# A change to a kernel

A Trainium2 kernel in raw Bass for eight cores. Each change is traced through the code before it is run; then its result is given, and at the end why.

## The inputs

The reference program's inputs, by name, type and shape, before any split over the cores:

~~~text
x: float32 [16, 128, 256]
ctx_2048: float32 [16, 128, 256]
mask_BxS2_bk0: bool [16, 128]
L0_attn_ln_g: float32 [256]
L0_attn_ln_b: float32 [256]
L0_attn_Wq: float32 [256, 256]
L0_attn_bq: float32 [256]
L0_attn_Wk: float32 [256, 256]
L0_attn_bk: float32 [256]
L0_attn_Wv: float32 [256, 256]
L0_attn_bv: float32 [256]
L0_attn_Wo: float32 [256, 256]
L0_attn_bo: float32 [256]
L0_xattn_norm_w: float32 [256]
L0_xattn_wq: float32 [256, 256]
L0_xattn_wk: float32 [256, 256]
L0_xattn_wv: float32 [256, 256]
L0_xattn_wo: float32 [256, 256]
L0_xattn_wg: float32 [256, 256]
L0_ffn_gate_w: float32 [8, 256]
L0_ffn_wd: float32 [8, 64, 256]
L0_ffn_bd: float32 [8, 64]
L0_ffn_wu: float32 [8, 256, 64]
L0_ffn_bu: float32 [8, 256]
L0_ffn_ws_d: float32 [64, 256]
L0_ffn_bs_d: float32 [64]
L0_ffn_ws_u: float32 [256, 64]
L0_ffn_bs_u: float32 [256]
~~~

## The kernel

This version passes the check below. Parts that the changes do not touch are left out, as marked.

~~~python
import concourse.bass as bass
from concourse import mybir
from contextlib import ExitStack
F32 = mybir.dt.float32
BF16 = mybir.dt.bfloat16
U8 = mybir.dt.uint8
ALU = mybir.AluOpType
ACT = mybir.ActivationFunctionType
AX = mybir.AxisListType
CORES = 8
BATCH = 16
NB = BATCH // CORES
P = 128
D = 256
KC = D // P
NH = 16
DH = D // NH
NR = 4
NJ = 2
HJ = NH // NJ
HP = HJ // 2
NE = 8
BD = 64
EC = NE * BD // P
HALF = KC * P
SCALE = DH ** -0.5
BIG = -1.0e30
EPS_LN = 1e-5
EPS_RMS = 1e-6
EPS_R = EPS_LN * EPS_RMS / (1.0 + EPS_RMS)
def decoder_layer(nc, x, ctx_in, mask_rows_in, mask_cols_in, cols_in, rows_in, wa_in, wo_a_in, wb_in, wdn_in,
                  wup_in, wsu_in, bsd_in, out):
    es = ExitStack()
    with es:
        def sb(name, shape, dt=F32):
            return es.enter_context(nc.sbuf_tensor(name, shape, dt))
        def sem(name):
            return es.enter_context(nc.semaphore(name))
        def each(name, shape, dt=F32):
            return [sb(f"{name}{b}", shape, dt) for b in range(NB)]
        def sems(names):
            return [[sem(f"{n}{b}") for b in range(NB)] for n in names.split()]
        identf = sb("identf", [P, P])
        identb = sb("identb", [P, P], BF16)
        ones = sb("ones", [P, P])
        warm_bf = sb("warm_bf", [P, P], BF16)
        neg_half = sb("neg_half", [P, 2])
        causal = sb("causal", [P, P], BF16)
        later = sb("later", [P, P], BF16)
        drop = sb("drop", [P, P], BF16)
        head_of = sb("head_of", [P, HP])
        head_row = sb("head_row", [P, HP, P], BF16)
        parity = sb("parity", [P, 2])
        wa = sb("wa", [P, 3, KC, D])
        wo_a = sb("wo_a", [P, KC, D])
        wb = sb("wb", [P, 5, KC, D])
        wdn = sb("wdn", [P, KC, NE * BD + BD + NE])
        wup = sb("wup", [P, EC, D])
        wsu = sb("wsu", [P, D])
        vecs = sb("vecs", [P, 5 * KC + EC])
        g_col, b_col, nw_col = (vecs[:, i * KC:(i + 1) * KC] for i in range(3))
        bq_col, bk_col = (vecs[:, i * KC:(i + 1) * KC] for i in range(3, 5))
        bd_col = vecs[:, 5 * KC:]
        nw_rms = sb("nw_rms", [P, KC])
        bsd_col = sb("bsd_col", [BD, 1])
        row_bc = sb("row_bc", [P, 3, D])
        mask_u8 = sb("mask_u8", [P, NB, P], U8)
        maskc_u8 = sb("maskc_u8", [P, NB], U8)
        mask_f = sb("mask_f", [P, NB, P])
        mask_any = sb("mask_any", [P, NB])
        none_valid = sb("none_valid", [P, NB])
        valid = sb("valid", [P, NB])
        counted = sb("counted", [P, NB])
        key_bias = sb("key_bias", [P, NB])
        mask_bf = sb("mask_bf", [P, NB, P], BF16)
        x_in, xn, x_bo = (each(n, [P, D]) for n in ("x_in", "xn", "x_bo"))
        c_t = sb("c_t", [P, NB, KC, P])
        t1, t2, t3 = (each(n, [P, KC, P]) for n in ("t1_", "t2_", "t3_"))
        q_a, q_b = (each(n, [P, KC, 2, P]) for n in ("q_a", "q_b"))
        k_a, k_b = (each(n, [P, KC, P]) for n in ("k_a", "k_b"))
        v_a, v_b = (each(n, [P, NH // 2, 3, DH]) for n in ("v_a", "v_b"))
        den_a = sb("den_a", [P, 3, DH])
        den_b = each("den_b", [P, 3, DH])
        nm = each("nm", [P, NR, 32], BF16)
        nmt = each("nmt", [P, P], BF16)
        e = each("e", [P, NR, KC, 2, P])
        rec = each("rec", [P, HALF])
        o_t = each("o_t", [P, KC, P])
        y_b, z_b, gate, x1, xr, x2, x2_b, o_out = (each(n, [P, D]) for n in (
            "y_b", "z_b", "gate", "x1_", "xr", "x2_", "x2_b", "o_out"))
        parts = sb("parts", [P, 4, NB, 12])
        mv_x, mv_a, mv_r, mv_b, mv_c = (each(n, [P, 2]) for n in ("mv_x", "mv_a", "mv_r", "mv_b", "mv_c"))
        rs_x, rs_a, rs_r, rs_b, rs_c = (each(n, [P, 1]) for n in ("rs_x", "rs_a", "rs_r", "rs_b", "rs_c"))
        warm = sb("warm", [P, 1])
        lg, top8, is_above, is_second, count, taken, chosen, share, comb = (
            each(n, [P, NE]) for n in "lg top8 is_above is_second count taken chosen share comb".split())
        middle, above = (each(n, [P, 1]) for n in ("middle", "above"))
        h, hc = (each(n, [P, EC, P]) for n in ("h", "hc"))
        hs = each("hs", [P, P])
        S = es.enter_context(nc.psum_tensor("S", [P, NR, KC, 2, P], F32))
        GA, GB = ([es.enter_context(nc.psum_tensor(f"{n}{b}", [P, 512], F32)) for b in range(NB)] for n in ("GA", "GB"))
        (vec_ld, mask_ld, c_ld, wq_ld, wk_ld, wv_ld, woa_ld, rows_ld, wkv_ld, wqg_ld, wob_ld, wdn_ld, wup_ld,
         wsu_ld, bsd_ld) = (sem(n) for n in "vec_ld mask_ld c_ld wq_ld wk_ld wv_ld woa_ld rows_ld wkv_ld wqg_ld "
                            "wob_ld wdn_ld wup_ld wsu_ld bsd_ld".split())
        x_ld, = sems("x_ld")
        out_st = sem("out_st")
        (warm_ok, fill_ok, ident_ok, pattern_ok, head_ok, rows_ok, keys_ok) = (
            sem(n) for n in "warm_ok fill_ok ident_ok pattern_ok head_ok rows_ok keys_ok".split())
        (max_mm, nm_ok, mt_mm, mt_sb, s_mm, e_ok, sum_mm, att_mm, o_ok, wo_mm) = sems(
            "max_mm nm_ok mt_mm mt_sb s_mm e_ok sum_mm att_mm o_ok wo_mm")
        (vex_ok, rsx_ok, xn_ok, xbo_ok, t1_mm, t1_sb, qa_mm, qa_sb, ka_mm, ka_sb, va_mm, vr_sb, va_sb, em_ok, ver_ok,
         rsr_ok, vea_ok, rsa_ok, rec_ok, xr_ok, x1_ok) = sems(
             "vex_ok rsx_ok xn_ok xbo_ok t1_mm t1_sb qa_mm qa_sb ka_mm ka_sb va_mm vr_sb va_sb em_ok ver_ok "
             "rsr_ok vea_ok rsa_ok rec_ok xr_ok x1_ok")
        (kb_mm, kb_sb, vb_mm, vb_sb, den_ok, t2_mm, t2_sb, qb_mm, qb_sb, gate_mm, gate_ok, veb_ok, rsb_ok, x2_ok,
         x2b_ok) = sems("kb_mm kb_sb vb_mm vb_sb den_ok t2_mm t2_sb qb_mm qb_sb gate_mm gate_ok veb_ok rsb_ok x2_ok x2b_ok")
        (t3_mm, t3_sb, lg_mm, lg_sb, mid_ok, share_ok, h_mm, h_ok, hs_mm, hs_ok, comb_ok, ct_mm, ct_sb, ce_mm, hc_ok,
         up_mm, vec_ok, rsc_ok, out_ok) = sems(
             "t3_mm t3_sb lg_mm lg_sb mid_ok share_ok h_mm h_ok hs_mm hs_ok comb_ok ct_mm ct_sb ce_mm hc_ok "
             "up_mm vec_ok rsc_ok out_ok")
        def job(n, j):
            return n * NJ + j + 1
        def chunks(t):
            return t.rearrange("p (c t) -> p c t", c=KC)
        def bank(r):
            return S[:, r, :, :, :].rearrange("p c a k -> p (c a k)")
        def up_bank(b):
            return (GA[0], bank(3))[b][:, 0:D]
        def spread_bank(b):
            return (GB[0], bank(1))[b]
        def turned(b):
            return GB[b][:, 0:P // 2].bitcast(BF16)
        def flat(t):
            return t.rearrange("p c t -> p (c t)")
        def pairs(t):
            return t.rearrange("p (h a d) -> p h a d", a=2, d=DH)
        block = es.enter_context(nc.Block())
        @block.sync
        def _(sp):
            def load(dst, src, loaded):
                sp.dma_start(dst, src).then_inc(loaded, 16)
            load(x_in[0][:, :], x[0], x_ld[0])
            load(wa[:, 0], wa_in[:, 0], wq_ld)
            load(x_in[1][:, :], x[1], x_ld[1])
            load(wa[:, 1], wa_in[:, 1], wk_ld)
            load(wa[:, 2], wa_in[:, 2], wv_ld)
            load(c_t[:, :, :, :], ctx_in, c_ld)
            load(wb[:, 2:4], wb_in[:, 2:4], wkv_ld)
            load(mask_u8[:, :, :].rearrange("p b k -> p (b k)"), mask_rows_in.to_broadcast([P, NB * P]), mask_ld)
            load(maskc_u8[:, :], mask_cols_in, mask_ld)
            load(wo_a[:, :, :], wo_a_in, woa_ld)
            load(row_bc[:, :, :].rearrange("p a n -> p (a n)"), rows_in.to_broadcast([P, 3 * D]), rows_ld)
            load(wb[:, 0:2], wb_in[:, 0:2], wqg_ld)
            load(wb[:, 4], wb_in[:, 4], wob_ld)
            load(wdn[:, :, :], wdn_in, wdn_ld)
            load(bsd_col[:, :], bsd_in, bsd_ld)
            load(wup[:, :, :], wup_in, wup_ld)
            load(wsu[:, :], wsu_in, wsu_ld)
            for b in range(NB):
                sp.wait_ge(out_ok[b], 1)
                sp.dma_start(out[b], o_out[b][:, :]).then_inc(out_st, 16)
            sp.wait_ge(out_st, 16 * NB)
        @block.gpsimd
        def _(pool):
            gp = nc.gpsimd
            def rstd(b, mv, rs, ve_ok, rs_ok):
                pool.wait_ge(ve_ok[b], 1)
                gp.tensor_tensor(rs[b][:, :], mv[b][:, 1:2], neg_half[:, 0:1], ALU.pow).then_inc(rs_ok[b], 1)
            def residual_a(b):
                if b == 0:
                    pool.wait_ge(rows_ld, 16)
                pool.wait_ge(xn_ok[b], 1)
                gp.tensor_tensor(x_bo[b][:, :], x_in[b][:, :], row_bc[:, 0, :], ALU.add).then_inc(xbo_ok[b], 1)
            def residual_c(b):
                pool.wait_ge(x2_ok[b], 1)
                gp.tensor_tensor(x2_b[b][:, :], x2[b][:, :], row_bc[:, 1, :], ALU.add).then_inc(x2b_ok[b], 1)
            def counted_keys(b):
                if b == 0:
                    pool.wait_ge(keys_ok, 1)
                gp.tensor_tensor(den_b[b][:, 0::2, :], den_a[:, 0::2, :],
                                 counted[:, b:b + 1].unsqueeze(1).to_broadcast([P, 2, DH]), ALU.mult).then_inc(den_ok[b], 1)
            def value_bias(b):
                if b == 0:
                    pool.wait_ge(rows_ld, 16)
                pool.wait_ge(vr_sb[b], 1)
                gp.tensor_tensor(v_a[b][:, :, 0::2, :], v_a[b][:, :, 0::2, :], pairs(row_bc[:, 2, :]), ALU.add).then_inc(va_sb[b], 1)
            def drop_later_keys(b):
                pool.wait_ge(e_ok[b], job(0, 0))
                weights = e[b][:, 0:2, :, :, :].rearrange("p r c a q -> p (r c a) q")
                gp.affine_select(out=weights, in_=weights, compare_op=ALU.is_ge, fill=0.0, base=0, pattern=[[0, HJ], [1, P]],
                                 channel_multiplier=-1).then_inc(em_ok[b], 1)
            gp.memset(identf[:, :], 0.0)
            gp.memset(identb[:, :], 0.0).then_inc(ident_ok, 1)
            pool.wait_ge(ident_ok, 1)
            for ident in (identf, identb):
                last = gp.affine_select(out=ident[:, :], in_=ident[:, :], compare_op=ALU.not_equal, fill=1.0,
                                        base=0, pattern=[[-1, P]], channel_multiplier=1)
            last.then_inc(ident_ok, 1)
            gp.memset(causal[:, :], 0.0)
            gp.memset(later[:, :], 0.0).then_inc(pattern_ok, 1)
            for b in range(NB):
                gp.memset(v_a[b][:, :, 1, :], 0.0)
                gp.memset(v_b[b][:, :, 1, :], 0.0)
                gp.memset(den_b[b][:, 1, :], 0.0).then_inc(den_ok[b], 1)
            pool.wait_ge(pattern_ok, 1)
            gp.affine_select(out=causal[:, :], in_=causal[:, :], compare_op=ALU.is_ge, fill=BIG,
                             base=0, pattern=[[-1, P]], channel_multiplier=1)
            gp.affine_select(out=later[:, :], in_=later[:, :], compare_op=ALU.is_ge, fill=BIG,
                             base=0, pattern=[[1, P]], channel_multiplier=-1).then_inc(pattern_ok, 1)
            pool.wait_ge(fill_ok, 1)
            rstd(0, mv_x, rs_x, vex_ok, rsx_ok)
            rstd(1, mv_x, rs_x, vex_ok, rsx_ok)
# ... lines 213 to 219 left out
            rstd(0, mv_a, rs_a, vea_ok, rsa_ok)
            drop_later_keys(1)
            rstd(1, mv_r, rs_r, ver_ok, rsr_ok)
            rstd(1, mv_a, rs_a, vea_ok, rsa_ok)
            counted_keys(1)
            rstd(0, mv_b, rs_b, veb_ok, rsb_ok)
            residual_c(0)
            rstd(1, mv_b, rs_b, veb_ok, rsb_ok)
            residual_c(1)
            rstd(0, mv_c, rs_c, vec_ok, rsc_ok)
            rstd(1, mv_c, rs_c, vec_ok, rsc_ok)
        @block.scalar
        def _(act):
            ac = nc.scalar
            act.dma_start(vecs[:, :], cols_in).then_inc(vec_ld, 16)
            act.wait_ge(fill_ok, 1)
            ac.activation(warm[:, :], neg_half[:, 0:1], ACT.Exp)
            act.wait_ge(head_ok, 1)
            ac.activation(head_row[:, :, :], head_of[:, :].unsqueeze(2).to_broadcast([P, HP, P]), ACT.Copy).then_inc(rows_ok, 1)
            act.wait_ge(vec_ld, 16)
            def normed_a(b):
                act.wait_ge(t1_mm[b], 1)
                ac.activation(t1[b][:, 0, :], GA[b][:, 0:P], ACT.Identity, scale=g_col[:, 0:1],
                              bias=b_col[:, 0:1]).then_inc(t1_sb[b], 1)
            def keys_a(b):
                act.wait_ge(ka_mm[b], 1)
                for c in range(KC):
                    last = ac.activation(k_a[b][:, c, :], GA[b][:, c * P:(c + 1) * P], ACT.Identity, bias=bk_col[:, c:c + 1])
                last.then_inc(ka_sb[b], 1)
            def values_a(b):
                act.wait_ge(va_mm[b], 1)
                ac.activation(v_a[b][:, :, 0::2, :], pairs(GA[b][:, 0:D]), ACT.Copy).then_inc(vr_sb[b], 1)
            def values_b(b):
                if b == 0:
                    act.wait_ge(keys_ok, 1)
                act.wait_ge(vb_mm[b], 1)
                ac.activation(v_b[b][:, :, 0::2, :], pairs(GA[b][:, 0:D]), ACT.Copy,
                              scale=valid[:, b:b + 1]).then_inc(vb_sb[b], 1)
            def keys_b(b):
                act.wait_ge(kb_mm[b], 1)
                ac.activation(flat(k_b[b][:, :, :]), GA[b][:, 0:HALF], ACT.Copy).then_inc(kb_sb[b], 1)
            def turned_maxima(n, b):
                act.wait_ge(mt_mm[b], n + 1)
                ac.activation(nmt[b][:, :], turned(b), ACT.Copy).then_inc(mt_sb[b], 1)
            def weights(n, b, j):
                act.wait_ge(s_mm[b], n + 1)
                ac.activation(e[b][:, 2 * j:2 * j + 2, :, :, :].rearrange("p r c a q -> p (r c a q)"),
                              S[:, 2 * j:2 * j + 2, :, :, :].rearrange("p r c a q -> p (r c a q)"), ACT.Exp,
                              scale=SCALE, bias=(0.0, key_bias[:, b:b + 1])[n]).then_inc(e_ok[b], 1)
            def gate_b(b):
                act.wait_ge(gate_mm[b], 1)
                ac.activation(gate[b][:, :], GA[b][:, 0:D], ACT.Tanh, scale=0.5).then_inc(gate_ok[b], 1)
            def share_of_two(b):
                act.wait_ge(mid_ok[b], 1)
                ac.activation(share[b][:, :], lg[b][:, :], ACT.Tanh, bias=middle[b][:, :]).then_inc(share_ok[b], 1)
            def turned_weights(b):
                act.wait_ge(ct_mm[b], 1)
                ac.activation(hs[b][BD:BD + NE, :], bank(2)[0:NE, 0:P], ACT.Copy).then_inc(ct_sb[b], 1)
            def turned_x2():
                act.wait_ge(t3_mm[1], 1)
                ac.activation(t3[1][:, 0, :], GA[1][:, 0:P], ACT.Copy).then_inc(t3_sb[1], 1)
            def shared_inner(b):
                if b == 0:
                    act.wait_ge(bsd_ld, 16)
                act.wait_ge(hs_mm[b], 1)
                ac.activation(hs[b][0:BD, :], GB[b][0:BD, 0:P], ACT.Gelu, bias=bsd_col[:, :]).then_inc(hs_ok[b], 1)
            def inner(b):
                act.wait_ge(h_mm[b], 1)
                for j in range(EC):
                    last = ac.activation(h[b][:, j, :], GA[b][:, j * P:(j + 1) * P], ACT.Gelu, bias=bd_col[:, j:j + 1])
                last.then_inc(h_ok[b], 1)
            def last_weights():
                weights(1, 1, 1)
                ac.activation(warm[:, :], neg_half[:, 0:1], ACT.Gelu)
# ... lines 294 to 327 left out
        def _(dve):
            v = nc.vector
            def statistics(b, i, y):
                v.bn_stats(parts[:, i, b, 0:6], y)
                dve.drain()
            def gathered(b, i, mv, ve_ok):
                v.bn_aggr(mv[b][:, :], parts[:, i, b, 0:9 + 3 * (i == 1)]).then_inc(ve_ok[b], 1)
            def normed(dst, y, mv, rs):
                return v.tensor_scalar(dst, y, mv[:, 0:1], rs[:, 0:1], ALU.subtract, ALU.mult)
            def statistics_x(b):
                dve.wait_ge(x_ld[b], 16)
                statistics(b, 0, x_in[b][:, :])
                gathered(b, 0, mv_x, vex_ok)
            def norm_x(b):
                dve.wait_ge(rsx_ok[b], 1)
                normed(xn[b][:, :], x_in[b][:, :], mv_x[b], rs_x[b]).then_inc(xn_ok[b], 1)
            def normed_a(b):
                dve.wait_ge(t1_mm[b], 1)
                v.tensor_scalar(t1[b][:, 1, :], GB[b][:, 0:P], g_col[:, 1:2], b_col[:, 1:2], ALU.mult,
                                ALU.add).then_inc(t1_sb[b], 1)
            def queries_a(b):
                dve.wait_ge(qa_mm[b], 1)
                for c in range(KC):
                    last = v.scalar_tensor_tensor(out=q_a[b][:, c, :, :],
                                                  in0=GB[b][:, c * P:(c + 1) * P].unsqueeze(1).to_broadcast([P, 2, P]),
                                                  scalar=bq_col[:, c:c + 1], in1=parity[:, :].unsqueeze(2).to_broadcast([P, 2, P]),
                                                  op0=ALU.add, op1=ALU.mult)
                last.then_inc(qa_sb[b], 1)
            def normed_b(b):
                dve.wait_ge(t2_mm[b], 1)
                v.tensor_tensor(t2[b][:, :, :], chunks(GB[b][:, 0:HALF]), nw_rms[:, :].unsqueeze(2).to_broadcast([P, KC, P]),
                                ALU.mult).then_inc(t2_sb[b], 1)
            def queries_b(b):
                dve.wait_ge(qb_mm[b], 1)
                for a in range(2):
                    last = v.tensor_scalar(q_b[b][:, :, a, :], chunks(GB[b][:, 0:HALF]), parity[:, a:a + 1], None, ALU.mult)
                last.then_inc(qb_sb[b], 1)
            def maxima(n, b):
                dve.wait_ge(max_mm[b], n + 1)
                v.tensor_reduce(nm[b][:, :, 0:HP], S[:, :, :, :, :].rearrange("p r c a k -> p r (c a) k"),
                                op=ALU.max, axis=AX.X, negate=True).then_inc(nm_ok[b], 1)
            def attended(n, b):
                dve.wait_ge(sum_mm[b], n + 1)
                v.reciprocal(rec[b][:, :], GA[b][:, 0:HALF]).then_inc(rec_ok[b], 1)
                dve.drain()
                dve.wait_ge(att_mm[b], n + 1)
                v.tensor_tensor(flat(o_t[b][:, :, :]), GB[b][:, 0:HALF], rec[b][:, :], ALU.mult).then_inc(o_ok[b], 1)
            def statistics_a(b):
                dve.wait_ge(wo_mm[b], 1)
                statistics(b, 1, GA[b][:, 0:D])
                v.bn_aggr(mv_r[b][:, :], parts[:, 1, b, 0:9]).then_inc(ver_ok[b], 1)
                gathered(b, 1, mv_a, vea_ok)
            def norm_a(b):
                dve.wait_ge(rsr_ok[b], 1)
                normed(xr[b][:, :], GA[b][:, 0:D], mv_r[b], rs_r[b]).then_inc(xr_ok[b], 1)
                dve.wait_ge(rsa_ok[b], 1)
                normed(x1[b][:, :], GA[b][:, 0:D], mv_a[b], rs_a[b]).then_inc(x1_ok[b], 1)
            def add_b(b):
                dve.wait_ge(gate_ok[b], 1)
                dve.wait_ge(wo_mm[b], 2)
                v.scalar_tensor_tensor(out=z_b[b][:, :], in0=gate[b][:, :], scalar=1.0, in1=GB[b][:, 0:D],
                                       op0=ALU.add, op1=ALU.mult)
                dve.drain()
                v.scalar_tensor_tensor(out=y_b[b][:, :], in0=z_b[b][:, :], scalar=0.5, in1=x1[b][:, :],
                                       op0=ALU.mult, op1=ALU.add)
                dve.drain()
                statistics(b, 2, y_b[b][:, :])
                gathered(b, 2, mv_b, veb_ok)
            def norm_b(b):
                dve.wait_ge(rsb_ok[b], 1)
                normed(x2[b][:, :], y_b[b][:, :], mv_b[b], rs_b[b]).then_inc(x2_ok[b], 1)
            def turned_x2(b):
                dve.wait_ge(t3_mm[b], 1)
                if b == 0:
                    v.tensor_copy(t3[b][:, 0, :], GA[b][:, 0:P]).then_inc(t3_sb[b], 1)
                v.tensor_copy(t3[b][:, 1, :], GB[b][:, 0:P]).then_inc(t3_sb[b], 1)
            def router(b):
                dve.wait_ge(lg_mm[b], 1)
# ... lines 406 to 410 left out
                v.scalar_tensor_tensor(out=middle[b][:, :], in0=largest, scalar=second, in1=neg_half[:, 0:1],
                                       op0=ALU.add, op1=ALU.mult).then_inc(mid_ok[b], 1)
                v.tensor_scalar(is_second[b][:, :], lg[b][:, :], second, 0.5, ALU.is_equal, ALU.mult)
                v.tensor_scalar(above[b][:, :], largest, second, 0.5, ALU.is_gt, ALU.mult)
# ... lines 415 to 422 left out
            def router_weights(b):
                dve.drain()
                dve.wait_ge(share_ok[b], 1)
                v.scalar_tensor_tensor(out=comb[b][:, :], in0=share[b][:, :], scalar=1.0, in1=chosen[b][:, :],
                                       op0=ALU.add, op1=ALU.mult).then_inc(comb_ok[b], 1)
            def weighted(b):
                dve.wait_ge(h_ok[b], 1)
                dve.wait_ge(ce_mm[b], 1)
                for half in range(2):
                    v.tensor_tensor(flat(hc[b][:, 2 * half:2 * half + 2, :]), flat(h[b][:, 2 * half:2 * half + 2, :]),
                                    spread_bank(b)[:, 2 * half * P:(2 * half + 2) * P], ALU.mult).then_inc(hc_ok[b], 1)
            def statistics_c(b):
                dve.wait_ge(up_mm[b], 1)
                statistics(b, 3, up_bank(b))
                gathered(b, 3, mv_c, vec_ok)
            def norm_c(b):
                dve.wait_ge(rsc_ok[b], 1)
                normed(o_out[b][:, :], up_bank(b), mv_c[b], rs_c[b]).then_inc(out_ok[b], 1)
            def masks():
                dve.wait_ge(mask_ld, 32)
                v.tensor_copy(mask_f[:, :, :], mask_u8[:, :, :])
                v.tensor_copy(valid[:, :], maskc_u8[:, :])
                dve.drain()
                v.tensor_reduce(mask_any[:, :], mask_f[:, :, :], op=ALU.max, axis=AX.X)
                dve.drain()
                v.tensor_scalar(none_valid[:, :], mask_any[:, :], -1.0, 1.0, ALU.mult, ALU.add)
                dve.drain()
                v.tensor_tensor(counted[:, :], valid[:, :], none_valid[:, :], ALU.max)
                for b in range(NB):
                    v.tensor_scalar(mask_bf[:, b, :], mask_f[:, b, :], none_valid[:, b:b + 1], 1.0, ALU.max, ALU.subtract)
                dve.drain()
                v.tensor_scalar(key_bias[:, :], counted[:, :], -BIG, BIG, ALU.mult, ALU.add).then_inc(keys_ok, 1)
            def norm_weight():
                dve.wait_ge(vec_ld, 16)
                v.tensor_scalar(nw_rms[:, :], nw_col, (1.0 + EPS_RMS) ** -0.5, None, ALU.mult)
            v.memset(warm_bf[:, :], 1.0).then_inc(warm_ok, 1)
            v.memset(parts[:, :, :, :], 0.0)
            v.memset(neg_half[:, :], -0.5)
            v.memset(ones[:, :], 1.0)
            v.memset(den_a[:, 0::2, :], 1.0)
            v.memset(den_a[:, 1, :], 0.0)
            dve.drain()
            for i in (0, 2, 3):
                v.memset(parts[:, i, :, 8:9], D * EPS_LN)
            v.memset(parts[:, 1, :, 8:9], D * EPS_R)
            v.memset(parts[:, 1, :, 11:12], D * (EPS_LN - EPS_R))
            for b in range(NB):
                v.memset(nm[b][:, :, :], 0.0)
                last = v.memset(hs[b][:, :], 0.0)
            last.then_inc(fill_ok, 1)
            dve.wait_ge(ident_ok, 2)
            v.reduce_sum(head_of[:, :], identf[:, :].rearrange("p (r h) -> p h r", h=32)[:, 0:HP, :],
                         axis=AX.X).then_inc(head_ok, 1)
            v.reduce_sum(parity[:, :], identf[:, :].rearrange("p (r a d) -> p a r d", a=2, d=DH), axis=AX.XY)
            v.memset(drop[:, :], -BIG / 32).then_inc(fill_ok, 1)
            statistics_x(0)
            norm_x(0)
            norm_weight()
            statistics_x(1)
            normed_a(0)
            norm_x(1)
            normed_a(1)
            queries_a(0)
            maxima(0, 0)
            queries_a(1)
            masks()
            attended(0, 0)
            maxima(0, 1)
            statistics_a(0)
            norm_a(0)
            normed_b(0)
            queries_b(0)
# ... lines 495 to 520 left out
        def _(pe):
            mm = nc.tensor.matmul
            def project_t(dst, w, src, m):
                for k in range(KC):
                    last = mm(dst, w[:, k, m * P:(m + 1) * P], src[:, k, :], start=(k == 0), stop=(k == KC - 1))
                return last
            def project(dst, src, w):
                for k in range(KC):
                    last = mm(dst, src[:, k, :], w[:, k, :], start=(k == 0), stop=(k == KC - 1))
                return last
            def turn(banks, src):
                for k, dst in enumerate(banks):
                    last = nc.tensor.transpose(dst[:, 0:P], src[:, k * P:(k + 1) * P], identf[:, :])
                return last
            def high(t):
                return t.bitcast(BF16)[:, 1::2]
            def keep_clock(r, n):
                for _ in range(n):
                    mm(bank(r).rearrange("p (n k) -> p n k", k=P), warm_bf[:, :],
                       warm_bf[:, :].unsqueeze(1).to_broadcast([P, 4, P]), start=True, stop=True)
            def turn_x(b):
                pe.wait_ge(xn_ok[b], 1)
                turn((GA[b], GB[b]), xn[b]).then_inc(t1_mm[b], 1)
            def query_a(b):
                pe.wait_ge(t1_sb[b], 2)
                if b == 0:
                    pe.wait_ge(wq_ld, 16)
                for c in range(KC):
                    last = project_t(GB[b][:, c * P:(c + 1) * P], wa[:, 0], t1[b], c)
                last.then_inc(qa_mm[b], 1)
            def key_a(b):
                if b == 0:
                    pe.wait_ge(wk_ld, 16)
                for c in range(KC):
                    last = project_t(GA[b][:, c * P:(c + 1) * P], wa[:, 1], t1[b], c)
                last.then_inc(ka_mm[b], 1)
            def value_a(b):
                pe.wait_ge(ka_sb[b], 1)
                if b == 0:
                    pe.wait_ge(wv_ld, 16)
                project(GA[b][:, 0:D], t1[b], wa[:, 2]).then_inc(va_mm[b], 1)
            def high_products(q, k):
                for c in range(KC):
                    for a in range(2):
                        for r in range(NR):
                            g = slice(32 * r, 32 * r + 32)
                            last = mm(S[:, r, c, a, :], high(q[g, c, a, :]), high(k[g, c, :]),
                                      start=False, stop=True, skip_group_check=True)
                return last
            def every_head(r):
                return S[:, r, :, :, :].rearrange("p c a k -> p (c a) k")
            def causal_a(b):
                if b == 0:
                    pe.wait_ge(pattern_ok, 2)
                for r in range(NR):
                    if b == 1 and r % 2 == 0:
                        pe.wait_ge(e_ok[0], job(0, r // 2))
                    mm(every_head(r), identb[:, :], causal[:, :].unsqueeze(1).to_broadcast([P, 4, P]), start=True, stop=False,
                       skip_group_check=True)
            def maxima_a(b):
                pe.wait_ge(qa_sb[b], 1)
                pe.wait_ge(ka_sb[b], 1)
                high_products(q_a[b], k_a[b]).then_inc(max_mm[b], 1)
            def turn_maxima(n, b):
                pe.wait_ge(nm_ok[b], n + 1)
                if n == 1:
                    pe.wait_ge(qb_sb[b], 1)
                nc.tensor.transpose(turned(b), nm[b][:, :, :].rearrange("p r h -> p (r h)"), identb[:, :]).then_inc(mt_mm[b], 1)
            def scores(n, b):
                q, k = ((q_a, k_a), (q_b, k_b))[n]
# ... lines 591 to 601 left out
                if n == 0 and b == 0:
                    pe.wait_ge(rows_ok, 1)
                for h in range(HP):
                    for r in range(NR):
# ... lines 606 to 623 left out
            def attend_a(b):
                pe.wait_ge(em_ok[b], 1)
                pe.wait_ge(e_ok[b], job(0, 1))
                pe.wait_ge(den_ok[b], 1)
                pe.wait_ge(va_sb[b], 1)
                pe.wait_ge(vb_sb[b], 1)
                attend(0, b)
            def residual_a(b):
                pe.wait_ge(xbo_ok[b], 1)
                pe.wait_ge(rec_ok[b], 1)
                mm(GA[b][:, 0:D], identf[:, :], x_bo[b][:, :], start=True, stop=False)
            def out_a(b):
                pe.wait_ge(o_ok[b], 1)
                for k in range(KC):
                    last = mm(GA[b][:, 0:D], o_t[b][:, k, :], wo_a[:, k, :], start=False, stop=(k == KC - 1))
                last.then_inc(wo_mm[b], 1)
            def key_b(b):
                if b == 0:
                    pe.wait_ge(wkv_ld, 16)
                    pe.wait_ge(c_ld, 16)
                pe.wait_ge(vr_sb[b], 1)
                for c in range(KC):
                    last = project_t(GA[b][:, c * P:(c + 1) * P], wb[:, 2], c_t[:, b], c)
                last.then_inc(kb_mm[b], 1)
            def value_b(b):
                pe.wait_ge(kb_sb[b], 1)
                project(GA[b][:, 0:D], c_t[:, b], wb[:, 3]).then_inc(vb_mm[b], 1)
            def turn_xr(b):
                pe.wait_ge(xr_ok[b], 1)
                turn((GB[b][:, 0:P], GB[b][:, P:2 * P]), xr[b]).then_inc(t2_mm[b], 1)
            def query_b(b):
                if b == 0:
                    pe.wait_ge(wqg_ld, 16)
                pe.wait_ge(t2_sb[b], 1)
                for c in range(KC):
                    last = project_t(GB[b][:, c * P:(c + 1) * P], wb[:, 0], t2[b], c)
                last.then_inc(qb_mm[b], 1)
            def gate_b(b):
                pe.wait_ge(x1_ok[b], 1)
                project(GA[b][:, 0:D], t2[b], wb[:, 1]).then_inc(gate_mm[b], 1)
            def masked_b(b):
                if b == 0:
                    pe.wait_ge(keys_ok, 1)
                    pe.wait_ge(fill_ok, 2)
                pe.wait_ge(e_ok[1 - b], job(b, NJ - 1))
                for r in range(NR):
                    g = slice(32 * r, 32 * r + 32)
                    mm(every_head(r), drop[g, :], mask_bf[g, b, :].unsqueeze(1).to_broadcast([32, 4, P]), start=True, stop=False,
                       skip_group_check=True)
            def maxima_b(b):
                pe.wait_ge(qb_sb[b], 1)
                pe.wait_ge(kb_sb[b], 1)
                high_products(q_b[b], k_b[b]).then_inc(max_mm[b], 1)
            def attend_b(b):
                pe.wait_ge(e_ok[b], job(1, NJ - 1))
                pe.wait_ge(den_ok[b], 2)
                pe.wait_ge(gate_ok[b], 1)
                attend(1, b)
            def out_b(b):
                if b == 0:
                    pe.wait_ge(wob_ld, 16)
                pe.wait_ge(o_ok[b], 2)
                project(GB[b][:, 0:D], o_t[b], wb[:, 4]).then_inc(wo_mm[b], 1)
            def turn_x2(b):
                pe.wait_ge(x2_ok[b], 1)
                turn((GA[b], GB[b]), x2[b]).then_inc(t3_mm[b], 1)
            def logits(b):
                if b == 0:
                    pe.wait_ge(wdn_ld, 16)
                    pe.wait_ge(e_ok[1], job(1, 0))
                else:
                    pe.wait_ge(lg_sb[0], 1)
                pe.wait_ge(t3_sb[b], 2)
                project(bank(1)[:, 0:NE], t3[b], wdn[:, :, NE * BD + BD:]).then_inc(lg_mm[b], 1)
            def down(b, part):
                for j in part:
                    for k in range(KC):
                        last = mm(GA[b][:, j * P:(j + 1) * P], wdn[:, k, j * P:(j + 1) * P], t3[b][:, k, :],
                                  start=(k == 0), stop=(k == KC - 1))
                if j == EC - 1:
                    last.then_inc(h_mm[b], 1)
            def shared_down(b):
                for k in range(KC):
                    last = mm(GB[b][0:BD, 0:P], wdn[:, k, NE * BD:NE * BD + BD], t3[b][:, k, :],
                              start=(k == 0), stop=(k == KC - 1))
                last.then_inc(hs_mm[b], 1)
            def spread(b):
                if b == 0:
                    pe.wait_ge(hs_ok[0], 1)
                    pe.wait_ge(e_ok[1], job(1, 1))
                pe.wait_ge(comb_ok[b], 1)
                for n in range(NE):
                    j, rows = n // 2, slice(n % 2 * BD, n % 2 * BD + BD)
                    last = mm(spread_bank(b)[rows, j * P:(j + 1) * P], comb[b][:, n:n + 1].to_broadcast([P, BD]), identf[:, :],
                              start=True, stop=True)
                last.then_inc(ce_mm[b], 1)
            def turn_comb(b):
                if b == 0:
                    pe.wait_ge(e_ok[1], job(1, 1))
                else:
                    pe.wait_ge(ct_sb[0], 1)
                pe.wait_ge(comb_ok[b], 1)
                nc.tensor.transpose(bank(2)[0:NE, 0:P], comb[b][:, :], identf[:, :]).then_inc(ct_mm[b], 1)
            def up_shared(b):
                if b == 0:
                    pe.wait_ge(wsu_ld, 16)
                pe.wait_ge(ct_sb[b], 1)
                pe.wait_ge(hs_ok[b], 1)
                mm(up_bank(b), hs[b][:, :], wsu[:, :], start=False, stop=False)
            def residual_c(b):
                pe.wait_ge(x2b_ok[b], 1)
                if b == 0:
                    pe.wait_ge(h_ok[0], 1)
                mm(up_bank(b), identf[:, :], x2_b[b][:, :], start=True, stop=False)
            def up(b, j):
                if b == 0:
                    pe.wait_ge(wup_ld, 16)
                pe.wait_ge(hc_ok[b], j // 2 + 1)
                last = mm(up_bank(b), hc[b][:, j, :], wup[:, j, :], start=False, stop=(j == EC - 1))
                if j == EC - 1:
                    last.then_inc(up_mm[b], 1)
            pe.wait_ge(warm_ok, 1)
            keep_clock(3, 10)
            keep_clock(3, 2)
            causal_a(0)
            pe.wait_ge(ident_ok, 2)
            turn_x(0)
            query_a(0)
            turn_x(1)
            key_a(0)
            query_a(1)
            maxima_a(0)
            value_a(0)
            key_a(1)
            key_b(0)
# ... lines 759 to 817 left out
def kernel(x, ctx_2048, mask_BxS2_bk0, L0_attn_ln_g, L0_attn_ln_b, L0_attn_Wq, L0_attn_bq, L0_attn_Wk,
# ... lines 819 to 824 left out
    A = np.asarray
    def k_rows(*ws):
        w = np.concatenate(ws, axis=1)
        return w.reshape(-1, P, w.shape[1]).transpose(1, 0, 2)
    def matrices(*ws):
        return np.stack([k_rows(w) for w in ws], axis=1)
    def columns(*vs):
        return np.concatenate([A(v).reshape(-1, P) for v in vs]).T
    wd, wu, mask = A(L0_ffn_wd), A(L0_ffn_wu), A(mask_BxS2_bk0)
    split = [
        ("x", A(x).reshape(CORES, NB, P, D)),
        ("ctx", A(ctx_2048).reshape(CORES, NB, P, KC, P).transpose(0, 4, 1, 3, 2)),
        ("mask_rows", mask.reshape(CORES, 1, NB * P)),
        ("mask_cols", mask.reshape(CORES, NB, P).transpose(0, 2, 1)),
    ]
    repeated = [
        ("vectors", columns(L0_attn_ln_g, L0_attn_ln_b, L0_xattn_norm_w, L0_attn_bq, L0_attn_bk, L0_ffn_bd)),
        ("rows", np.concatenate([A(L0_attn_bo), A(L0_ffn_bs_u), A(L0_attn_bv)])[None]),
        ("wa", matrices(A(L0_attn_Wq), A(L0_attn_Wk), A(L0_attn_Wv))),
        ("wo_a", k_rows(A(L0_attn_Wo))),
        ("wb", matrices(A(L0_xattn_wq).T, A(L0_xattn_wg).T, A(L0_xattn_wk).T, A(L0_xattn_wv).T, A(L0_xattn_wo).T)),
        ("wdn", k_rows(wd.reshape(-1, D).T, A(L0_ffn_ws_d).T, A(L0_ffn_gate_w).T)),
        ("wup", k_rows(wu.transpose(0, 2, 1).reshape(-1, D))),
        ("wsu", np.concatenate([A(L0_ffn_ws_u).T, A(L0_ffn_bu), np.zeros((P - BD - NE, D), np.float32)])),
        ("bsd", A(L0_ffn_bs_d)[:, None]),
    ]
    nc = bacc.Bacc("TRN2", target_bir_lowering=False, num_devices=CORES)
    in_maps, args = [{} for _ in range(CORES)], []
    for name, a in split + repeated:
        own = [np.ascontiguousarray(part) for part in a] if name in dict(split) else [np.ascontiguousarray(a)] * CORES
        for in_map, part in zip(in_maps, own):
            in_map[f"in_{name}"] = part
        args.append(nc.dram_tensor(f"in_{name}", own[0].shape, mybir.dt.from_np(own[0].dtype), kind="ExternalInput").ap())
    out = nc.dram_tensor("out", (NB, P, D), F32, kind="ExternalOutput").ap()
# ... lines 859 to 862 left out
~~~

## The check

Each version is built for the chip and then run in the instruction-level simulator with its race detector on. The run must end, and the outputs must be finite and agree with the reference within bounds. A version can fail by a data race, a semaphore race, a deadlock, NaN or inf, wrong values, a read of memory that it has not written, or a refusal by the build. The simulator fills memory that was never written with NaN and refuses most reads of bytes that still belong to an earlier tile. The race detector takes semaphore waits and drains, with what follows from them, as order. Queue order serves between TensorE's matmuls and transposes, except in the row-tile case below; on another engine it does not order a compute instruction's write after an earlier compute instruction's read, whatever the distance. It also counts as data races, when nothing orders them, two engines on one PSUM bank and 32-partition quadrant, reads included; two matmuls from different row tiles of one tiling mode into one bank and quadrant; and two Pool instructions in which different Q7 cores both read or both write the same 16 partitions, the cores being counted from each operand's start partition. A wait on an engine's compute instruction covers its earlier compute instructions. Most reads of SBUF or PSUM bytes last written under another tensor's name are refused, padding included.

## Change 1, to the kernel above

~~~diff
--- before.py
+++ after.py
@@ -28,7 +28,7 @@
 EPS_LN = 1e-5
 EPS_RMS = 1e-6
 EPS_R = EPS_LN * EPS_RMS / (1.0 + EPS_RMS)
-def decoder_layer(nc, x, ctx_in, mask_rows_in, mask_cols_in, cols_in, rows_in, wa_in, wo_a_in, wb_in, wdn_in,
+def decoder_layer(nc, x, ctx_in, mask_in, cols_in, rows_in, wa_in, wo_a_in, wb_in, wdn_in,
                   wup_in, wsu_in, bsd_in, out):
     es = ExitStack()
     with es:
@@ -47,7 +47,6 @@
         neg_half = sb("neg_half", [P, 2])
         causal = sb("causal", [P, P], BF16)
         later = sb("later", [P, P], BF16)
-        drop = sb("drop", [P, P], BF16)
         head_of = sb("head_of", [P, HP])
         head_row = sb("head_row", [P, HP, P], BF16)
         parity = sb("parity", [P, 2])
@@ -63,16 +62,16 @@
         bd_col = vecs[:, 5 * KC:]
         nw_rms = sb("nw_rms", [P, KC])
         bsd_col = sb("bsd_col", [BD, 1])
-        row_bc = sb("row_bc", [P, 3, D])
-        mask_u8 = sb("mask_u8", [P, NB, P], U8)
-        maskc_u8 = sb("maskc_u8", [P, NB], U8)
-        mask_f = sb("mask_f", [P, NB, P])
-        mask_any = sb("mask_any", [P, NB])
-        none_valid = sb("none_valid", [P, NB])
+        row_bc = sb("row_bc", [P, 2, D])
+        mask_u8 = sb("mask_u8", [P, P], U8)
+        mask_f = sb("mask_f", [P, P])
+        mask_any = sb("mask_any", [P, 1])
+        none_valid = sb("none_valid", [P, 1])
+        mask_rows = sb("mask_rows", [P, 2, P], BF16)
         valid = sb("valid", [P, NB])
         counted = sb("counted", [P, NB])
         key_bias = sb("key_bias", [P, NB])
-        mask_bf = sb("mask_bf", [P, NB, P], BF16)
+        mask_bf = sb("mask_bf", [P, P], BF16)
         x_in, xn, x_bo = (each(n, [P, D]) for n in ("x_in", "xn", "x_bo"))
         c_t = sb("c_t", [P, NB, KC, P])
         t1, t2, t3 = (each(n, [P, KC, P]) for n in ("t1_", "t2_", "t3_"))
@@ -86,8 +85,8 @@
         e = each("e", [P, NR, KC, 2, P])
         rec = each("rec", [P, HALF])
         o_t = each("o_t", [P, KC, P])
-        y_b, z_b, gate, x1, xr, x2, x2_b, o_out = (each(n, [P, D]) for n in (
-            "y_b", "z_b", "gate", "x1_", "xr", "x2_", "x2_b", "o_out"))
+        y_b, z_b, gate, x1, xr, x2, o_out = (each(n, [P, D]) for n in (
+            "y_b", "z_b", "gate", "x1_", "xr", "x2_", "o_out"))
         parts = sb("parts", [P, 4, NB, 12])
         mv_x, mv_a, mv_r, mv_b, mv_c = (each(n, [P, 2]) for n in ("mv_x", "mv_a", "mv_r", "mv_b", "mv_c"))
         rs_x, rs_a, rs_r, rs_b, rs_c = (each(n, [P, 1]) for n in ("rs_x", "rs_a", "rs_r", "rs_b", "rs_c"))
@@ -104,8 +103,8 @@
                             "wob_ld wdn_ld wup_ld wsu_ld bsd_ld".split())
         x_ld, = sems("x_ld")
         out_st = sem("out_st")
-        (warm_ok, fill_ok, ident_ok, pattern_ok, head_ok, rows_ok, keys_ok) = (
-            sem(n) for n in "warm_ok fill_ok ident_ok pattern_ok head_ok rows_ok keys_ok".split())
+        (warm_ok, clear_ok, fill_ok, ident_ok, pattern_ok, head_ok, rows_ok, mask_ok, cols_mm, keys_ok) = (
+            sem(n) for n in "warm_ok clear_ok fill_ok ident_ok pattern_ok head_ok rows_ok mask_ok cols_mm keys_ok".split())
         (max_mm, nm_ok, mt_mm, mt_sb, s_mm, e_ok, sum_mm, att_mm, o_ok, wo_mm) = sems(
             "max_mm nm_ok mt_mm mt_sb s_mm e_ok sum_mm att_mm o_ok wo_mm")
         (vex_ok, rsx_ok, xn_ok, xbo_ok, t1_mm, t1_sb, qa_mm, qa_sb, ka_mm, ka_sb, va_mm, vr_sb, va_sb, em_ok, ver_ok,
@@ -113,7 +112,7 @@
              "vex_ok rsx_ok xn_ok xbo_ok t1_mm t1_sb qa_mm qa_sb ka_mm ka_sb va_mm vr_sb va_sb em_ok ver_ok "
              "rsr_ok vea_ok rsa_ok rec_ok xr_ok x1_ok")
         (kb_mm, kb_sb, vb_mm, vb_sb, den_ok, t2_mm, t2_sb, qb_mm, qb_sb, gate_mm, gate_ok, veb_ok, rsb_ok, x2_ok,
-         x2b_ok) = sems("kb_mm kb_sb vb_mm vb_sb den_ok t2_mm t2_sb qb_mm qb_sb gate_mm gate_ok veb_ok rsb_ok x2_ok x2b_ok")
+        ) = sems("kb_mm kb_sb vb_mm vb_sb den_ok t2_mm t2_sb qb_mm qb_sb gate_mm gate_ok veb_ok rsb_ok x2_ok")
         (t3_mm, t3_sb, lg_mm, lg_sb, mid_ok, share_ok, h_mm, h_ok, hs_mm, hs_ok, comb_ok, ct_mm, ct_sb, ce_mm, hc_ok,
          up_mm, vec_ok, rsc_ok, out_ok) = sems(
              "t3_mm t3_sb lg_mm lg_sb mid_ok share_ok h_mm h_ok hs_mm hs_ok comb_ok ct_mm ct_sb ce_mm hc_ok "
@@ -144,12 +143,10 @@
             load(x_in[1][:, :], x[1], x_ld[1])
             load(wa[:, 1], wa_in[:, 1], wk_ld)
             load(wa[:, 2], wa_in[:, 2], wv_ld)
+            load(row_bc[:, :, :].rearrange("p a n -> p (a n)"), rows_in.to_broadcast([P, 2 * D]), rows_ld)
             load(c_t[:, :, :, :], ctx_in, c_ld)
             load(wb[:, 2:4], wb_in[:, 2:4], wkv_ld)
-            load(mask_u8[:, :, :].rearrange("p b k -> p (b k)"), mask_rows_in.to_broadcast([P, NB * P]), mask_ld)
-            load(maskc_u8[:, :], mask_cols_in, mask_ld)
             load(wo_a[:, :, :], wo_a_in, woa_ld)
-            load(row_bc[:, :, :].rearrange("p a n -> p (a n)"), rows_in.to_broadcast([P, 3 * D]), rows_ld)
             load(wb[:, 0:2], wb_in[:, 0:2], wqg_ld)
             load(wb[:, 4], wb_in[:, 4], wob_ld)
             load(wdn[:, :, :], wdn_in, wdn_ld)
@@ -171,9 +168,6 @@
                     pool.wait_ge(rows_ld, 16)
                 pool.wait_ge(xn_ok[b], 1)
                 gp.tensor_tensor(x_bo[b][:, :], x_in[b][:, :], row_bc[:, 0, :], ALU.add).then_inc(xbo_ok[b], 1)
-            def residual_c(b):
-                pool.wait_ge(x2_ok[b], 1)
-                gp.tensor_tensor(x2_b[b][:, :], x2[b][:, :], row_bc[:, 1, :], ALU.add).then_inc(x2b_ok[b], 1)
             def counted_keys(b):
                 if b == 0:
                     pool.wait_ge(keys_ok, 1)
@@ -183,7 +177,7 @@
                 if b == 0:
                     pool.wait_ge(rows_ld, 16)
                 pool.wait_ge(vr_sb[b], 1)
-                gp.tensor_tensor(v_a[b][:, :, 0::2, :], v_a[b][:, :, 0::2, :], pairs(row_bc[:, 2, :]), ALU.add).then_inc(va_sb[b], 1)
+                gp.tensor_tensor(v_a[b][:, :, 0::2, :], v_a[b][:, :, 0::2, :], pairs(row_bc[:, 1, :]), ALU.add).then_inc(va_sb[b], 1)
             def drop_later_keys(b):
                 pool.wait_ge(e_ok[b], job(0, 0))
                 weights = e[b][:, 0:2, :, :, :].rearrange("p r c a q -> p (r c a) q")
@@ -223,15 +217,16 @@
             rstd(1, mv_a, rs_a, vea_ok, rsa_ok)
             counted_keys(1)
             rstd(0, mv_b, rs_b, veb_ok, rsb_ok)
-            residual_c(0)
             rstd(1, mv_b, rs_b, veb_ok, rsb_ok)
-            residual_c(1)
             rstd(0, mv_c, rs_c, vec_ok, rsc_ok)
             rstd(1, mv_c, rs_c, vec_ok, rsc_ok)
         @block.scalar
         def _(act):
             ac = nc.scalar
             act.dma_start(vecs[:, :], cols_in).then_inc(vec_ld, 16)
+            act.wait_ge(clear_ok, 1)
+            for r in range(NR):
+                act.dma_start(mask_u8[32 * r:32 * r + NB, :], mask_in).then_inc(mask_ld, 16)
             act.wait_ge(fill_ok, 1)
             ac.activation(warm[:, :], neg_half[:, 0:1], ACT.Exp)
             act.wait_ge(head_ok, 1)
@@ -439,23 +434,27 @@
                 dve.wait_ge(rsc_ok[b], 1)
                 normed(o_out[b][:, :], up_bank(b), mv_c[b], rs_c[b]).then_inc(out_ok[b], 1)
             def masks():
-                dve.wait_ge(mask_ld, 32)
-                v.tensor_copy(mask_f[:, :, :], mask_u8[:, :, :])
-                v.tensor_copy(valid[:, :], maskc_u8[:, :])
-                dve.drain()
-                v.tensor_reduce(mask_any[:, :], mask_f[:, :, :], op=ALU.max, axis=AX.X)
+                dve.wait_ge(mask_ld, 16 * NR)
+                v.tensor_copy(mask_f[:, :], mask_u8[:, :])
+                v.tensor_copy(mask_rows[:, 0, :], mask_u8[:, :])
+                dve.drain()
+                v.tensor_reduce(mask_any[:, :], mask_f[:, :], op=ALU.max, axis=AX.X)
                 dve.drain()
                 v.tensor_scalar(none_valid[:, :], mask_any[:, :], -1.0, 1.0, ALU.mult, ALU.add)
                 dve.drain()
-                v.tensor_tensor(counted[:, :], valid[:, :], none_valid[:, :], ALU.max)
-                for b in range(NB):
-                    v.tensor_scalar(mask_bf[:, b, :], mask_f[:, b, :], none_valid[:, b:b + 1], 1.0, ALU.max, ALU.subtract)
-                dve.drain()
-                v.tensor_scalar(key_bias[:, :], counted[:, :], -BIG, BIG, ALU.mult, ALU.add).then_inc(keys_ok, 1)
+                v.tensor_scalar(mask_rows[:, 1, :], mask_f[:, :], none_valid[:, :], None, ALU.max)
+                dve.drain()
+                v.tensor_scalar(mask_bf[:, :], mask_rows[:, 1, :], 1.0, -BIG, ALU.subtract, ALU.mult).then_inc(mask_ok, 1)
+            def mask_columns():
+                dve.wait_ge(cols_mm, 1)
+                v.tensor_copy(valid[:, :], GB[1][:, 0:NB])
+                v.tensor_copy(counted[:, :], GB[1][:, NB:2 * NB])
+                v.tensor_scalar(key_bias[:, :], GB[1][:, NB:2 * NB], 1.0, -BIG, ALU.subtract, ALU.mult).then_inc(keys_ok, 1)
             def norm_weight():
                 dve.wait_ge(vec_ld, 16)
                 v.tensor_scalar(nw_rms[:, :], nw_col, (1.0 + EPS_RMS) ** -0.5, None, ALU.mult)
             v.memset(warm_bf[:, :], 1.0).then_inc(warm_ok, 1)
+            v.memset(mask_u8[:, :], 0).then_inc(clear_ok, 1)
             v.memset(parts[:, :, :, :], 0.0)
             v.memset(neg_half[:, :], -0.5)
             v.memset(ones[:, :], 1.0)
@@ -468,15 +467,16 @@
             v.memset(parts[:, 1, :, 11:12], D * (EPS_LN - EPS_R))
             for b in range(NB):
                 v.memset(nm[b][:, :, :], 0.0)
-                last = v.memset(hs[b][:, :], 0.0)
+                last = v.memset(hs[b][:, :], 1.0)
             last.then_inc(fill_ok, 1)
             dve.wait_ge(ident_ok, 2)
             v.reduce_sum(head_of[:, :], identf[:, :].rearrange("p (r h) -> p h r", h=32)[:, 0:HP, :],
                          axis=AX.X).then_inc(head_ok, 1)
             v.reduce_sum(parity[:, :], identf[:, :].rearrange("p (r a d) -> p a r d", a=2, d=DH), axis=AX.XY)
-            v.memset(drop[:, :], -BIG / 32).then_inc(fill_ok, 1)
             statistics_x(0)
+            masks()
             norm_x(0)
+            mask_columns()
             norm_weight()
             statistics_x(1)
             normed_a(0)
@@ -485,7 +485,6 @@
             queries_a(0)
             maxima(0, 0)
             queries_a(1)
-            masks()
             attended(0, 0)
             maxima(0, 1)
             statistics_a(0)
@@ -539,8 +538,15 @@
                     mm(bank(r).rearrange("p (n k) -> p n k", k=P), warm_bf[:, :],
                        warm_bf[:, :].unsqueeze(1).to_broadcast([P, 4, P]), start=True, stop=True)
             def turn_x(b):
+                if b == 1:
+                    pe.wait_ge(keys_ok, 1)
                 pe.wait_ge(xn_ok[b], 1)
                 turn((GA[b], GB[b]), xn[b]).then_inc(t1_mm[b], 1)
+            def mask_columns():
+                pe.wait_ge(mask_ok, 1)
+                for i in range(2):
+                    last = mm(GB[1][:, i * NB:(i + 1) * NB], mask_rows[0:32, i, :], identb[0:32, 0:NB], start=True, stop=True)
+                last.then_inc(cols_mm, 1)
             def query_a(b):
                 pe.wait_ge(t1_sb[b], 2)
                 if b == 0:
@@ -663,12 +669,12 @@
                 project(GA[b][:, 0:D], t2[b], wb[:, 1]).then_inc(gate_mm[b], 1)
             def masked_b(b):
                 if b == 0:
-                    pe.wait_ge(keys_ok, 1)
-                    pe.wait_ge(fill_ok, 2)
+                    pe.wait_ge(mask_ok, 1)
+                    pe.wait_ge(rows_ok, 1)
                 pe.wait_ge(e_ok[1 - b], job(b, NJ - 1))
                 for r in range(NR):
                     g = slice(32 * r, 32 * r + 32)
-                    mm(every_head(r), drop[g, :], mask_bf[g, b, :].unsqueeze(1).to_broadcast([32, 4, P]), start=True, stop=False,
+                    mm(every_head(r), head_row[g, b, :], mask_bf[g, :].unsqueeze(1).to_broadcast([32, 4, P]), start=True, stop=False,
                        skip_group_check=True)
             def maxima_b(b):
                 pe.wait_ge(qb_sb[b], 1)
@@ -731,10 +737,9 @@
                 pe.wait_ge(hs_ok[b], 1)
                 mm(up_bank(b), hs[b][:, :], wsu[:, :], start=False, stop=False)
             def residual_c(b):
-                pe.wait_ge(x2b_ok[b], 1)
                 if b == 0:
                     pe.wait_ge(h_ok[0], 1)
-                mm(up_bank(b), identf[:, :], x2_b[b][:, :], start=True, stop=False)
+                mm(up_bank(b), identf[:, :], x2[b][:, :], start=True, stop=False)
             def up(b, j):
                 if b == 0:
                     pe.wait_ge(wup_ld, 16)
@@ -749,6 +754,7 @@
             pe.wait_ge(ident_ok, 2)
             turn_x(0)
             query_a(0)
+            mask_columns()
             turn_x(1)
             key_a(0)
             query_a(1)
@@ -834,18 +840,17 @@
     split = [
         ("x", A(x).reshape(CORES, NB, P, D)),
         ("ctx", A(ctx_2048).reshape(CORES, NB, P, KC, P).transpose(0, 4, 1, 3, 2)),
-        ("mask_rows", mask.reshape(CORES, 1, NB * P)),
-        ("mask_cols", mask.reshape(CORES, NB, P).transpose(0, 2, 1)),
+        ("mask", mask.reshape(CORES, NB, P)),
     ]
     repeated = [
         ("vectors", columns(L0_attn_ln_g, L0_attn_ln_b, L0_xattn_norm_w, L0_attn_bq, L0_attn_bk, L0_ffn_bd)),
-        ("rows", np.concatenate([A(L0_attn_bo), A(L0_ffn_bs_u), A(L0_attn_bv)])[None]),
+        ("rows", np.concatenate([A(L0_attn_bo), A(L0_attn_bv)])[None]),
         ("wa", matrices(A(L0_attn_Wq), A(L0_attn_Wk), A(L0_attn_Wv))),
         ("wo_a", k_rows(A(L0_attn_Wo))),
         ("wb", matrices(A(L0_xattn_wq).T, A(L0_xattn_wg).T, A(L0_xattn_wk).T, A(L0_xattn_wv).T, A(L0_xattn_wo).T)),
         ("wdn", k_rows(wd.reshape(-1, D).T, A(L0_ffn_ws_d).T, A(L0_ffn_gate_w).T)),
         ("wup", k_rows(wu.transpose(0, 2, 1).reshape(-1, D))),
-        ("wsu", np.concatenate([A(L0_ffn_ws_u).T, A(L0_ffn_bu), np.zeros((P - BD - NE, D), np.float32)])),
+        ("wsu", np.concatenate([A(L0_ffn_ws_u).T, A(L0_ffn_bu), A(L0_ffn_bs_u)[None], np.zeros((P - BD - NE - 1, D), np.float32)])),
         ("bsd", A(L0_ffn_bs_d)[:, None]),
     ]
     nc = bacc.Bacc("TRN2", target_bir_lowering=False, num_devices=CORES)
~~~

### Trace

1. The diff, hunk by hunk.
 - Signature: `mask_rows_in, mask_cols_in` become `mask_in`. `drop` goes.
 - `row_bc` has 2 rows. `mask_u8`, `mask_f`, `mask_bf` become `[P, P]`, and `mask_any`, `none_valid` become `[P, 1]`. `mask_rows [P, 2, P]` BF16 is new. `x2_b` goes.
 - Semaphores: `clear_ok`, `mask_ok`, `cols_mm` are added. The pair `x2b_ok` goes.
 - SP: the two mask loads go, and `rows_in` moves earlier with 2·D columns.
 - Pool: `residual_c` goes, and `value_bias` reads row 1.
 - Activation: it waits on `clear_ok`, then issues four mask DMAs.
 - DVE: `masks` is rewritten. `mask_columns` is new and reads `GB[1][:, 0:4]`. `mask_u8` is cleared, `hs` is filled with 1.0, the `drop` memset goes, and both mask functions sit around `norm_x(0)`.
 - PE: `turn_x(1)` waits on `keys_ok`. `mask_columns` is placed after `query_a(0)`. `masked_b` uses `head_row` and `mask_bf`. `residual_c` reads `x2`.
 - Host: one mask input, two rows, and `bs_u` as row 72 of `wsu`.

2. Names and counts. The trimmed tuple has kb_mm, kb_sb, vb_mm, vb_sb, den_ok, t2_mm, t2_sb, qb_mm, qb_sb, gate_mm, gate_ok, veb_ok, rsb_ok, x2_ok, which is 14, and the string has 14. The singles tuple has 10 names and the string has 10. Semaphores: 15 loads, 1 store, 2 `x_ld`, 10 singles and 64 pairs give 156. SBUF shrinks.

3. Mask loads. Does anything race with the clear? `v.memset(mask_u8[:, :], 0).then_inc(clear_ok, 1)` precedes `act.wait_ge(clear_ok, 1)`, and only then are the DMAs issued. They cover partitions 0-1, 32-33, 64-65 and 96-97, which are disjoint. Four increments of 16 give 64, and `dve.wait_ge(mask_ld, 16 * NR)` waits for 64. The full count means all four landed, so the shared semaphore is sound here.

4. Arithmetic of `masks`. For a real row with some valid key, `mask_any` = 1 and `none_valid` = 0, so `mask_rows[:, 1]` equals the mask and `mask_bf` = (m − 1)·1e30, that is 0 or −1e30. For an all-zero row, `none_valid` = 1, row 1 is all ones and `mask_bf` = 0. Padding rows behave as all-zero rows and give 0. Each dependent pair has a `dve.drain()` between. The last instruction raises `mask_ok`, and both halves of `mask_rows` are before it and behind drains.

5. Masking through `head_row`. `head_of[p, h]` sums `identf[p, 32r + h]` over r, hence is 1 where p mod 32 = h. So `head_row[g, b, :]` is one only on partition 32r + b, and the product with `mask_bf[g, :]` puts row b's mask on all 128 query partitions. With b = 0 it picks partition 32r, with b = 1 partition 32r + 1. The four row tiles go to four banks r = 0..3, so no bank is shared. `rows_ok` orders the Activation write of `head_row`, and `mask_ok` orders `mask_bf`. This closes correctly.

6. Shapes of the new PE products. `mask_rows[0:32, i, :]` is 32 by 128 and `identb[0:32, 0:NB]` is 32 by 2, both BF16. The output is `[128, 2]` in `GB[1]`, at columns 0:2 and 2:4. Does the second `start=True` spoil the first? Under the Trainium skill's PSUM page, `first_mm` clears bits, not data. Nothing adds to columns 0:2 afterwards, so the values stay. Rows 0 and 1 give the two batch columns. The DVE reads come after `cols_mm`, and `turn_x(1)` rewrites `GB[1]` only after `keys_ok`, which sits on the last of the three reads. The buffer hand-over is protected.

7. The shared bias. `hs` is now 1.0 everywhere before later writes. Rows 0-63 are overwritten by `shared_inner` and rows 64-71 by `turned_weights`. Row 72 stays 1 and meets `L0_ffn_bs_u`; rows 73-127 meet zeros. `P - BD - NE - 1` = 55 zero rows complete 128. So `x2` alone in `residual_c` is right. Its write is ordered for PE by `pe.wait_ge(x2_ok[b], 1)` in `turn_x2`, which the same PE queue has to pass before `h_ok[0]` or the later products can matter; the exact call order is in the omitted tail.

8. Removed waits. `fill_ok` now reaches 1 only. The one wait for 2 was in `masked_b`, and it was replaced. `x2b_ok` had one waiter, also removed. `rows_ld` still gives 16 once.

9. Now the order of new waits across queues. Does each engine reach the increments the others need? The DVE calls, in order, are `statistics_x(0)`, `masks()`, `norm_x(0)`, `mask_columns()`, `norm_weight()`, `statistics_x(1)`, `normed_a(0)`. The PE calls are `turn_x(0)`, `query_a(0)`, `mask_columns()`, `turn_x(1)`.
 - `statistics_x(0)` waits on `x_ld[0]`, Pool raises `rsx_ok[0]`, `norm_x(0)` raises `xn_ok[0]` to 1, PE's `turn_x(0)` passes and `t1_mm[0]` = 1.
 - DVE enters `mask_columns` and stops at `dve.wait_ge(cols_mm, 1)`, value 0.
 - PE enters `query_a(0)` and stops at `pe.wait_ge(t1_sb[0], 2)`.
 - Activation's `normed_a(0)` raises `t1_sb[0]` to 1 with chunk 0. Chunk 1 is written by DVE's `normed_a(0)`, `v.tensor_scalar(t1[b][:, 1, :], ...).then_inc(t1_sb[b], 1)`, three calls behind the stopped wait.

10. Can anything else give the missing count? `cols_mm` is raised only by PE's `mask_columns`, which follows `query_a(0)`. The printed increments of `t1_sb` are one in Activation's `normed_a` and one in DVE's. Activation's call list is in lines 294 to 327, left out, but the printed definition handles chunk 0 only, and chunk 1 needs DVE in any case. A wait stops its own engine's queue, so DVE cannot go round `cols_mm` and PE cannot go round `t1_sb[0]`. Thus PE needs DVE's `normed_a(0)`, DVE needs PE's `mask_columns`, and each stands behind the other's wait. The cycle does not depend on timing.

11. Is something met before it? Up to the stop, the new accesses are the cleared and loaded mask, the `masks` chain and the Activation DMAs, all ordered in steps 3 and 4. No new operand printed is illegal for its engine: mask DMAs touch SBUF only, Pool gains no PSUM operand, and each DVE instruction in `mask_columns` has one PSUM input.

12. Weighing. The data path of the mask change is consistent, including its padding rows and the bias row. The call placement is not: `query_a(0)` before PE's `mask_columns()` combined with DVE's `mask_columns()` before `normed_a(0)` closes a cycle over `cols_mm` and `t1_sb[0]` on every schedule. The forecast is a deadlock near the start, with `cols_mm` at 0 and `t1_sb[0]` at 1. Omitted parts of `scores`, `attend`, `router` and `kernel` are not needed for this verdict.

Verdict before the run: it deadlocks (chance of passing: 2 in 100).

### Result

The version deadlocked.

~~~text
DeadlockException: Deadlock detected!
simulate(): machine quiescent with 21 timeline(s) still parked — deadlock:
  core 0 I-102: parked on SemWait { wait: SyncWait { sync_type: semaphore, id: 149, ant_name: Some("vex_ok1"), wait_mode: sem_ge_imm, wait_value: Some(1), wait_reg: None }, receive_overhead_ns: 35 }
  core 0 I-152: parked on SemWait { wait: SyncWait { sync_type: semaphore, id: 157, ant_name: Some("t1_mm1"), wait_mode: sem_ge_imm, wait_value: Some(1), wait_reg: None }, receive_overhead_ns: 8 }
  core 0 I-266: parked on SemWait { wait: SyncWait { sync_type: semaphore, id: 126, ant_name: Some("cols_mm"), wait_mode: sem_ge_imm, wait_value: Some(1), wait_reg: None }, receive_overhead_ns: 7 }
[cut]
~~~

## Trying a fix

Steps 9 and 10 found this: the message's `cols_mm` wait (I-266, value 1) is DVE's; the waits on `vex_ok1` (I-102) and `t1_mm1` (I-152) are downstream, and PE's line is cut. A repair can free `cols_mm` from `t1_sb[0]`; moving PE's call adds no DVE stall.

~~~diff
--- before.py
+++ after.py
@@ -754,6 +754,6 @@
             pe.wait_ge(ident_ok, 2)
             turn_x(0)
+            mask_columns()
             query_a(0)
-            mask_columns()
             turn_x(1)
             key_a(0)
~~~

`mask_ok` is raised before `xn_ok[0]`, so after `turn_x(0)` PE's `mask_columns` cannot stall. It raises `cols_mm`; DVE then reaches `normed_a(0)` and brings `t1_sb[0]` to 2 for `query_a(0)`. `GB[1]` is still guarded by `keys_ok`. No count or space changes. The remaining risk is a later fault the deadlock hid, in left-out calls around `residual_c` or the mask products; it weighs little. Chance of passing: 87 in 100.

The patched version failed with a data race.

~~~text
RaceCondition: Single-core race (core 0)
READ(wo_a) without proper synchronization with prior op WRITE(wo_a) that updates woa_ld to 16, but this READ only waited on woa_ld >= 0. The prior op is SDMA packets on HWDGE queue of SP (qSPDynamicHW) engines 0,1,2,3,4,5,6,7,8,9,10,11,12,13,14,15 (#8 on engine 0).
Prior Instruction I-60 :  SP DMACopy out=[dt.float32@wo_a_set:[[512, 128], [1, 512]]] in=[dt.float32@in_wo_a_set:[[512, 128], [1, 512]]] queue=qSPDynamicHW mode=Copy oob_is_err=True cce_op=AluOpType.bypass single_packet=False ant_dge_precooked=True  update:S[woa_ld]+=16
Current Instruction I-606 :  PE Matmult wait:S[o_ok0]>=1 out=[dt.float32@GA0_set:[[512, 128], [1, 256]]] in=[dt.float32@wo_a_set:[[512, 128], [1, 256]], dt.float32@o_t0_set:[[256, 128], [1, 128]]] start_tensor_calc=False stop_tensor_calc=False tile_size=(128, 128) tile_position=(0, 0) 
~~~

### A second try, on top of the first

The first fault is gone: PE is now at I-606, past both waits of the cycle, and a fault that it hid shows. The message gives SP's I-60 writing `wo_a` with `woa_ld` += 16, and `out_a(0)`'s product reading it with `woa_ld` >= 0. No printed line waits on `woa_ld`. Before the change the `rows_in` load followed `wo_a_in` on SP. Each engine's semaphore write lands only after that engine's earlier writes, so `rows_ld` at 16 covered `wo_a`, and reached PE through Pool's `xbo_ok[0]`. The change moved `rows_in` ahead of `wo_a_in`. A repair must order that load before `out_a(0)`. A direct wait keeps the new load order. The other loads that `rows_ld` used to cover and that remain on SP have printed waits of their own: `x_ld`, `wq_ld`, `wk_ld`, `wv_ld`, `c_ld`, `wkv_ld`.

~~~diff
--- before.py
+++ after.py
@@ -640,4 +640,6 @@
                 mm(GA[b][:, 0:D], identf[:, :], x_bo[b][:, :], start=True, stop=False)
             def out_a(b):
+                if b == 0:
+                    pe.wait_ge(woa_ld, 16)
                 pe.wait_ge(o_ok[b], 1)
                 for k in range(KC):
~~~

`woa_ld` reaches 16 from one load that SP issues without waiting on any engine, so the wait cannot close a cycle. PE's queue then carries the order to `out_a(1)`, likely called after `out_a(0)`. No semaphore or space is added. A further order lost with `x2b_ok` or with the old `masked_b` waits could still show in left-out calls, but the printed waits on `x2_ok`, `rows_ok` and `mask_ok` cover the operands, so this weighs little. Chance of passing: 88 in 100.

The patched version passed the check.

The second run confirms both hunks together in the simulator; no chip ran the patched version. The first run tested the PE move alone and got past the cycle. The patch cures both faults, adds no order beyond need and gives up no part of the change. Loading `rows_in` behind `wo_a_in` again would, by the code, also restore the lost order (not run). That `out_a(0)` is called before `out_a(1)` was a guess at left-out lines.

## Why change 1 failed

Two rules decide the case.

- **The deadlock:** a wait holds everything behind it on its own engine's queue. This comes from the code's structure and the parked waits. Before the change DVE had no wait for a PE product between `norm_x(0)` and `normed_a(0)`, so `query_a(0)` always got its second count. The Trainium skill's page "Debugging Trainium Hangs" names an unsatisfiable set of semaphore waits as a cause of hangs, so a chip would hang too (not run).
- **The race:** a read of loaded data needs that load's full count, or a later count that covers it. The Trainium skill's page "DMA: Bandwidth & Descriptors" says that the semaphore increment lands only after every earlier write from the same DMA engine. `wo_a` had been protected only by a load issued behind it, and the reordering took that away. Such cover, between two loads issued by SP, needs the later load to run on every DMA engine that moved the bytes read; here both loads span 128 partitions and so use all 16.

The trace in hindsight. The forecast of a deadlock was right. Steps 9 and 10 decided it, and the runs bear them out. No change to the mask arithmetic was needed.

There is an omission. Step 1 notes that `rows_in` "moves earlier", yet step 8 only checks that "`rows_ld` still gives 16 once". It does not ask which earlier loads that count had covered. The run of the first try showed the unordered read of `wo_a`, a second fault that the deadlock had hidden. Step 11 looked only up to the stop, so it could not meet it.

Step 7 leaned on the left-out call order for `x2_ok`. The pass of the patched version supports it in the simulator only.

To carry over. When a change adds a round trip between two in-order queues, list the calls on each queue and check that neither engine's new wait stands ahead of an increment that the other needs first. When a load is moved, also check which buffers had no wait of their own and lived on the moved load's count.
